# A change to a kernel

A Trainium2 kernel in raw Bass. Each change is traced through the code before it is run; then its result is given, and at the end why.

## The inputs

From the reference program:

~~~python
kernel_name = 'mk_gnn_ffn_d1_gnn_r8_6b59af'
~~~

The reference program's inputs, by name, type and shape:

~~~text
x: float32 [1250, 512]
src: int32 [20000]
dst: int32 [20000]
L0_gnn_Wq: float32 [512, 2048]
L0_gnn_bq: float32 [2048]
L0_gnn_Wk: float32 [512, 2048]
L0_gnn_bk: float32 [2048]
L0_gnn_Wv: float32 [512, 2048]
L0_gnn_bv: float32 [2048]
L0_gnn_Wskip: float32 [512, 2048]
L0_gnn_bskip: float32 [2048]
L0_gnn_Wlin: float32 [2048, 512]
L0_gnn_blin: float32 [512]
L0_gnn_gamma: float32 [512]
L0_gnn_beta: float32 [512]
L0_ffn_and_w1: float32 [160, 160]
L0_ffn_and_b1: float32 [160]
L0_ffn_and_w2: float32 [160, 160]
L0_ffn_and_b2: float32 [160]
L0_ffn_or_w1: float32 [160, 160]
L0_ffn_or_b1: float32 [160]
L0_ffn_or_w2: float32 [160, 160]
L0_ffn_or_b2: float32 [160]
L0_ffn_xor_w1: float32 [160, 160]
L0_ffn_xor_b1: float32 [160]
L0_ffn_xor_w2: float32 [160, 160]
L0_ffn_xor_b2: float32 [160]
~~~

## The kernel

This version passes the check below. Parts that the changes do not touch are left out, as marked.

~~~python
from contextlib import ExitStack
import numpy as np
import concourse.bass as bass
from concourse import mybir
F32 = mybir.dt.float32
F32R = mybir.dt.float32r
BF16 = mybir.dt.bfloat16
F16 = mybir.dt.float16
I32 = mybir.dt.int32
U16 = mybir.dt.uint16
U8 = mybir.dt.uint8
ALU = mybir.AluOpType
ACT = mybir.ActivationFunctionType
AX_X = mybir.AxisListType.X
N = 1250
E = 20000
D = 512
H = 4
P = 128
R = 128
NT = -(-N // R)
ER = 125
ET = E // ER
KC = D // P
# ... lines 25 to 28 left out
NS = -(-N // P)
# ... lines 30 to 33 left out
LAST_ROWS = N - (NS - 1) * P
SPARE = 2 * ER
RESULTS = 3
RING = 13
MARGIN = 2
SCALE = 1.0 / float(np.sqrt(D))
MASKED = 1.0e30
# ... lines 41 to 46 stand in the diff
FEAT_ROWS = 3 * OPS * ROW_FEAT
Z_LOW = 80
ROUND = 12582912.0
LO_HI_OUT = 80
G_PROD, M_PROD, K_PROD = range(3)
LAST_G = 3 * (H - 1)
# ... lines 53 to 89 left out
def graph_layer(nc, x, src, dst, weights, bias_cols, blin, gamma, beta, mlp_w1, mlp_w2, mlp_b2, out):
    mats = nc.dram_tensor("products", [2 * H, P, 2, KC, D], F32).ap()
    regrouped = nc.dram_tensor("regrouped", [2, P, Q, NS * QR], F32).ap()
    with ExitStack() as ctx:
        at = [(nc.sbuf_base + 511) // 512 * 512]
        sizes = {F32: 4, F32R: 4, I32: 4, BF16: 2, F16: 2, U16: 2}
        def put(name, shape, dt):
            t = nc.alloc_sbuf_tensor_at(name, shape, dt, offset=at[0])
            at[0] += (int(np.prod(shape[1:])) * sizes[dt] + 31) // 32 * 32
            return t
        def sem(name):
            return ctx.enter_context(nc.semaphore(name))
        xT_at = at[0]
        xT = [put(f"xT_{s}", [P, KC, XW], F32R) for s in ("hi", "lo")]
        first_at = at[0]
        count = put("count", [P, NT, PLANES * NP], U16)
        aside_at = first_at + (NT - X_ASIDE) * PLANES * NP * 2
        acc_at = at[0]
        acc = put("acc", [P, NT, D], F32)
# ... lines 109 to 125 left out
        nib_id = put("nib_id", [P, 16], F32)
# ... lines 127 to 136 left out
        at[0] = (at[0] + 511) // 512 * 512
        arena = at[0]
        opnd = [[put(f"opnd{i}_{s}", [P, KC, D], F32R) for s in ("hi", "lo")] for i in range(4)]
        stage = [put(f"stage{i}", [P, KC, D], F32) for i in range(2)]
        prod_parts = put("prod_parts", [P, 2, KC, D], F32R)
        prod = [prod_parts[:, s] for s in range(2)]
        ring_at = at[0]
# ... lines 144 to 148 left out
        edge_p_at = at[0]
# ... lines 150 to 166 left out
        rows = stage[0][0:4, 2, :]
        cd_rows = stage[1][0:2 * H].rearrange("p k n -> p (k n)")[:, 0:XW]
        assert at[0] <= nc.sbuf_usable_end, at[0] - nc.sbuf_usable_end
        at[0] = ring_at
        srow_bc = put("srow_bc", [P, D], F32)
        assert at[0] <= ring_at + 2 * RING * NP, at[0] - ring_at
        at[0] = edge_p_at
        vrow_bc = put("vrow_bc", [P, D], F32)
        assert at[0] <= edge_p_at + 2 * 4 * ET + 4 * NP, at[0] - edge_p_at
        at[0] = xT_at
        early = [put(f"early{i}", [P, KC, D], F32) for i in range(2)]
        assert at[0] <= first_at, at[0] - first_at
        at[0] = (aside_at + 31) // 32 * 32
        x_aside = put("x_aside", [P, X_ASIDE, D], F32)
        assert at[0] <= acc_at, at[0] - acc_at
        at[0] = first_at
        feat3 = put("feat3", [P, 3, OPS, ROW_FEAT], F32R)
        featT = put("featT", [FEAT_ROWS, R], F32R)
# ... lines 185 to 190 stand in the diff
        mbuf = put("mbuf", [P, 2, KC, D], F32R)
        gbuf = put("gbuf", [P, 2, KC, D], F32R)
        tT = put("tT", [P, 2, KC, T_SLOTS, P], F32R)
        pT = put("pT", [P, 2, NS, P], F32R)
        y = put("y", [P, 2, NS, D], F32R)
        maskb = put("maskb", [P, N], BF16)
        prob = [put(f"prob{i}", [P, XW], F32) for i in range(2)]
        whole = put("whole", [P, Q, NS, QR], F32)
        assert at[0] <= nc.sbuf_usable_end, at[0] - nc.sbuf_usable_end
        at[0] = arena
        gamma_bc = put("gamma_bc", [P, D], F32)
        beta_bc = put("beta_bc", [P, D], F32)
        w2_bc = put("w2_bc", [P, OPS * HID], F32)
        w1_parts = put("w1_parts", [FEAT_ROWS, 2, OPS * HID], F32R)
        b2_bc = put("b2_bc", [P, OPS], F32)
        xres = [put(f"xres{i}", [P, D], F32) for i in range(2)]
        centred = put("centred", [P, D], F32)
        tail_end = at[0]
        at[0] = tail_end - 2 * 4 * D
        w1_raw = put("w1_raw", [FEAT_ROWS, 2, OPS * HID], F32)
# ... lines 211 to 216 stand in the diff
        ps_r = ctx.enter_context(nc.psum_tensor("ps_r", [P, 2, BANK], F32))
        wbank = [ps_t[:, 0, :], ps_t[:, 1, :], ps_o[:, :], ps_r[:, 0, :]]
        ps_brow = ps_r[0:4, 1, :]
        ps_uv = ps_s[0:2 * H, BANK:3 * BANK].rearrange("p (a n) -> p a n", a=2)
        ps_uvT = [ps_s[:, BANK * (1 + a):BANK * (1 + a) + KC * 2 * H] for a in range(2)]
        ps_bcast = [ps_s[0:R, 2 * BANK:3 * BANK], ps_r[0:R, 1, :]]
        ps_cd = ps_s[0:R, 0:NT * 2 * H].rearrange("p (t s h) -> p t h s", s=2, h=H)
        ps_cc = ps_s[0:R, NT * 2 * H:NT * 2 * H + H]
        ps_total = ps_s[0:1, BANK:BANK + NT * SUMS]
        s_bits, s_top, s_nib = small[0:R, 0:64], small[0:R, 64:68], small[0:R, 68:72]
        s_w = [small[0:R, 72 + OPS * i:72 + OPS * i + OPS] for i in range(2)]
        s_gate = [small[0:R, 78 + i:79 + i] for i in range(2)]
        s_b2 = [small[0:R, 80 + i:81 + i] for i in range(2)]
        s_act, s_flag, s_part = small[0:R, 82:83], small[0:R, 83:86], small[0:R, 86:89]
# ... lines 231 to 237 stand in the diff
        early_in = [sem(f"early_in{i}") for i in range(2)]
        prod_out = [sem(f"prod_out{i}") for i in range(KC)]
        dve_step, pool_step, tail_step = sem("dve_step"), sem("pool_step"), sem("tail_step")
        ids_ready, consts_ready = sem("ids_ready"), sem("consts_ready")
        hi_ready = [sem(f"hi_ready{i}") for i in range(2)]
        split_ready = [sem(f"split_ready{i}") for i in range(2)]
# ... lines 244 to 261 left out
        rot_done, rot_hi, rot_free = sem("rot_done"), sem("rot_hi"), sem("rot_free")
# ... lines 263 to 267 left out
        stored, whole_in = sem("stored"), sem("whole_in")
        out_ps, acc_ready = sem("out_ps"), sem("acc_ready")
        h_mean, h_square, h_rstd = sem("h_mean"), sem("h_square"), sem("h_rstd")
        xb_ready, res_ready = sem("xb_ready"), sem("res_ready")
        z_mean, z_square, z_rstd, z_scale = sem("z_mean"), sem("z_square"), sem("z_rstd"), sem("z_scale")
        rows_marked, w1_ready = sem("rows_marked"), sem("w1_ready")
# ... lines 274 to 280 stand in the diff
        def feat_bank(t):
# ... lines 282 to 287 stand in the diff
            return early[n - 2] if n in (2, 3) else stage[n % 2]
        def last_use(n):
            h, m = divmod(n, 5)
            return 3 * h + (0, 0, 1, 2, 2)[m]
        t_jobs = {2: [(1, 0), (1, 1)], 3: [(1, 2), (1, 3)], 5: [(2, 0)], 7: [(2, 1)]}
        next_jobs = {NT: [(0, 0), (0, 1)], NT + 1: [(0, 2), (0, 3)]}
# ... lines 294 to 303 left out
        LAST_T = fill["t", t_jobs[7][-1]]
# ... lines 305 to 322 left out
        def rot(h, local):
            return 4 + 20 * h + local
        @block.sync
        def _(sp):
            for k in range(KC):
                for n in range(2):
                    sp.dma_start(stage[n][:, k, :], weights[n][0][:, k, :]).then_inc(first_in[n][k], 16)
            sp.dma_start(bcol[:], bias_cols).then_inc(bias_in, 16)
            for n in (3, 2):
                sp.dma_start(early[n - 2][:], weights[n][0]).then_inc(early_in[n - 2], 16)
            for i, ends in enumerate((src, dst)):
                for a, w in EDGE_ROWS:
                    sp.dma_start(edge_i[a:a + w, i, :], ends[a:a + w, :]).then_inc(edges_in, 16)
            full = R * (NT - 1)
            x_tiles = x[0:full, :].rearrange("(t p) n -> p t n", p=R)
            sp.dma_start(x_aside[:], x_tiles[:, 0:X_ASIDE, :]).then_inc(x_in, 16)
            sp.dma_start(acc[:, X_ASIDE:NT - 1, :], x_tiles[:, X_ASIDE:NT - 1, :]).then_inc(x_in, 16)
            sp.wait_ge(pads_ready, 1)
            sp.dma_start(acc[0:LAST_ROWS, NT - 1, :], x[full:N, :]).then_inc(x_in, 16)
            for n in range(4, 5 * H):
                if n < 6:
                    sp.wait_ge(first_lo, 2 * KC)
                else:
                    sp.wait_ge(split_ready[n % 2], n // 2 - 1)
                sp.dma_start(stage[n % 2][:], weights[n % 5][n // 5]).then_inc(stage_in[n % 2], 16)
            sp.wait_ge(onehot_used, uses_before(NT, 0))
            sp.dma_start(srow_bc[0:R, :], blin.partition_broadcast(R)).then_inc(blin_in, 16)
            sp.wait_ge(prod_done, 12 * H)
            for i in range(KC):
                sp.wait_ge(prod_out[i], 32 * H)
            sp.dma_start(gbuf[:].bitcast(F32), mats[0]).then_inc(g_in, 16)
            sp.dma_start(mbuf[:].bitcast(F32), mats[1]).then_inc(m_in, 16)
            def regroup(h, d):
                n = NT * h + d
                sp.wait_ge(turned, n + 1)
                to = regrouped[d % 2].rearrange("(r a) q c -> q a r c", r=Q)
                for q in range(Q):
                    part = prob[1][QR * q:QR * q + QR, :].rearrange("p (r c) -> p r c", r=Q)
                    sp.dma_start(to[q], part).then_inc(stored, 16)
                sp.wait_ge(stored, 16 * Q * (n + 1))
                sp.wait_ge(pt_free, 2 * n + 1)
                sp.dma_start(whole[:].rearrange("p q k b -> p (q k b)"),
                             regrouped[d % 2].rearrange("p q c -> p (q c)")).then_inc(whole_in, 16)
            with sp.Fori(0, H - 1) as h:
                for d in range(NT):
                    regroup(h, d)
                    if d == 1:
                        sp.wait_ge(rot_done, rot(h, LAST_Y + 1))
                        sp.dma_start(mbuf[:].bitcast(F32), mats[bass.ds(2 * h + 3, 1)][0]).then_inc(m_in, 16)
                    if d == 7:
                        sp.wait_ge(rot_done, rot(h, LAST_T + 1))
                        sp.dma_start(gbuf[:].bitcast(F32), mats[bass.ds(2 * h + 2, 1)][0]).then_inc(g_in, 16)
            for d in range(2):
                regroup(H - 1, d)
            sp.wait_ge(rot_done, rot(H - 1, LAST_Y + 1))
            sp.dma_start(gamma_bc[0:R, :], gamma.partition_broadcast(R)).then_inc(tail_in, 16)
            sp.dma_start(beta_bc[0:R, :], beta.partition_broadcast(R)).then_inc(tail_in, 16)
            sp.dma_start(w2_bc[0:R, :], mlp_w2.partition_broadcast(R)).then_inc(tail_in, 16)
            sp.dma_start(b2_bc[0:R, :], mlp_b2.partition_broadcast(R)).then_inc(tail_in, 16)
# ... lines 382 to 391 stand in the diff
                if d >= 4:
                    store(d - 4)
                if d < NT - 1:
                    regroup(H - 1, d)
# ... lines 396 to 403 stand in the diff
        @block.gpsimd
        def _(pool):
            nc.gpsimd.iota(node_id[0:ER, :], [[1, XW]], base=0, channel_multiplier=0,
                           allow_small_or_imprecise_dtypes=True).then_inc(ids_ready, 1)
            nc.gpsimd.memset(ones[:], 1.0).then_inc(pool_step, 1)
            nc.gpsimd.memset(ident[:], 0.0).then_inc(pool_step, 1)
# ... lines 410 to 418 left out
            nc.gpsimd.iota(nib_id[0:R, :], [[1, 16]], base=int(ROUND), channel_multiplier=0,
# ... lines 420 to 429 left out
            def link(ins):
                steps[0] += 1
                ins.then_inc(pool_step, 1)
                pool.wait_ge(pool_step, steps[0])
            def factors(t, ready):
                link(nc.gpsimd.tensor_scalar(veps[0:R, t], mv[0:R, t, 1], EPS, None, ALU.add))
                link(nc.gpsimd.tensor_tensor(rstd[0:R, t], veps[0:R, t], eps_pow[0:R, t], ALU.pow))
                link(nc.gpsimd.tensor_tensor(nmr[0:R, t], mv[0:R, t, 0], rstd[0:R, t], ALU.mult))
                nc.gpsimd.tensor_scalar(nmr[0:R, t], nmr[0:R, t], -1.0, None, ALU.mult).then_inc(ready, 1)
# ... lines 439 to 446 left out
            link(nc.gpsimd.memset(row_mask[:, 0:1], 1.0))
            for base, way in ((-OPS * ROW_FEAT, 1), (2 * OPS * ROW_FEAT - 1, -1)):
                link(nc.gpsimd.affine_select(out=row_mask[:, 0:1], in_=row_mask[:, 0:1], compare_op=ALU.is_ge,
                                             fill=0.0, base=base, pattern=[[0, 1]], channel_multiplier=way))
            nc.gpsimd.tensor_scalar(row_mask[:, 1:2], row_mask[:, 0:1], -1.0, 1.0, ALU.mult,
                                    ALU.add).then_inc(rows_marked, 1)
            def inverse_spread(t, square, ready):
                link(nc.gpsimd.tensor_scalar(veps[0:R, t:t + 1], stats[0:R, t, square:square + 1], 1.0 / D, EPS,
                                             ALU.mult, ALU.add))
                nc.gpsimd.tensor_tensor(rstd[0:R, t:t + 1], veps[0:R, t:t + 1], eps_pow[0:R, t:t + 1],
                                        ALU.pow).then_inc(ready, 1)
            def h_factor(t):
                pool.wait_ge(h_square, t + 1)
                inverse_spread(t, 1, h_rstd)
            def z_factors(t):
# ... lines 462 to 464 left out
                nc.gpsimd.tensor_scalar(stats[0:R, t, 4:5], rstd[0:R, t:t + 1], 1.0, None, ALU.add)
                nc.gpsimd.tensor_scalar(nmr[0:R, t:t + 1], mv[0:R, t, 1:2], rstd[0:R, t:t + 1], -1.0,
                                        ALU.mult, ALU.mult).then_inc(z_scale, 1)
            def choice(t):
                z, w = z_low[t % 2], s_w[t % 2]
                pool.wait_ge(z_low_ready, t + 1)
                link(nc.gpsimd.tensor_scalar(s_flag, z[0:R, 1:4], 0.5, None, ALU.is_gt))
                nc.gpsimd.tensor_copy(w[:, 0:1], s_flag[:, 0:1])
                link(nc.gpsimd.tensor_scalar(s_act, s_flag[:, 0:1], -1.0, 1.0, ALU.mult, ALU.add))
                link(nc.gpsimd.tensor_tensor(w[:, 1:2], s_act, s_flag[:, 1:2], ALU.mult))
                nc.gpsimd.tensor_tensor(w[:, 2:3], s_act, w[:, 1:2], ALU.subtract).then_inc(choice_ready, 1)
# ... lines 476 to 515 stand in the diff
                for n in operands(p):
                    if n % 2 == odd:
                        if n == 3:
                            act.wait_ge(diag_ready, 1)
                        elif n == 2:
                            act.wait_ge(early_in[odd], 16)
                        else:
# ... lines 523 to 542 left out
            def save_product_hi(p, i):
                h, kind = divmod(p, 3)
                if kind == K_PROD:
                    if h == 0:
                        act.wait_ge(prod_done, 4 * p + i + 1)
                        act.wait_ge(prod_free, 4 * p + i)
                        nc.scalar.activation(acc[:, i, :], wbank[bank_of("P", p, i)], ACT.Copy).then_inc(prod_free, 1)
                    if h == H - 1:
                        act.wait_ge(prod_free, 4 * p + i + 1)
                        act.wait_ge(prod_out[i], 32 * H)
                        nc.scalar.activation(prod[0][:, i, :], acc[:, i, :], ACT.Copy).then_inc(prod_hi, 1)
# ... lines 554 to 595 left out
            def rotating_hi(h, local, kind, a):
                r = rot(h, local)
                act.wait_ge(rot_done, r + 1)
# ... lines 599 to 628 left out
            def h_squares(t):
                act.wait_ge(acc_ready, NT * H + t + 1)
                nc.scalar.activation(mv[0:R, t, 0:1], stats[0:R, t, 0:1], ACT.Copy, scale=1.0 / D).then_inc(h_mean, 1)
                act.wait_ge(h_mean, t + 1)
                nc.scalar.activation(junk[0:R, :], acc[0:R, t, :], ACT.Square, scale=-1.0, bias=mv[0:R, t, 0:1],
                                     accum_out=stats[0:R, t, 1:2]).then_inc(h_square, 1)
            def z_squares(t):
                act.wait_ge(res_ready, t + 1)
                nc.scalar.activation(mv[0:R, t, 1:2], stats[0:R, t, 2:3], ACT.Copy, scale=1.0 / D).then_inc(z_mean, 1)
                act.wait_ge(z_mean, t + 1)
                nc.scalar.activation(junk[0:R, :], acc[0:R, t, :], ACT.Square, scale=-1.0, bias=mv[0:R, t, 1:2],
                                     accum_out=stats[0:R, t, 3:4]).then_inc(z_square, 1)
            def scale_rows(t):
                act.wait_ge(z_scale, t + 1)
                act.wait_ge(z_low_ready, t + 1)
                nc.scalar.activation(acc[0:R, t, :], acc[0:R, t, :], ACT.Identity, scale=stats[0:R, t, 4:5],
                                     bias=nmr[0:R, t:t + 1]).then_inc(o_scaled, 1)
# ... lines 646 to 673 left out
            def last_head(h):
                for t in range(NT - 2):
                    rotating_hi(h, t, "y", t)
                for d in range(NT):
# ... lines 678 to 692 left out
                    if d >= 2:
                        h_squares(d - 2)
                        z_squares(d - 2)
                last_high(h, 0)
                last_high(h, 1)
                scale_rows(NT - 3)
# ... lines 699 to 708 stand in the diff
                head(h)
            last_head(H - 1)
        @block.vector
        def _(dve):
            steps = [0]
            def link(ins):
                steps[0] += 1
                ins.then_inc(dve_step, 1)
                dve.wait_ge(dve_step, steps[0])
            def split_lo(p, odd):
                for n in operands(p):
                    if n % 2 == odd:
                        dve.wait_ge(hi_ready[odd], n // 2)
                        nc.vector.tensor_tensor(opnd[n % 4][1][:], raw(n)[:], opnd[n % 4][0][:].bitcast(F32),
                                                ALU.subtract).then_inc(split_ready[odd], 1)
            def onehots(some):
                for t in some:
# ... lines 726 to 729 left out
                    nc.vector.tensor_scalar(onehot_src[i][0:ER, 0:NP], node_id[0:ER, 0:NP],
                                            edge_p[0:ER, 0, t:t + 1], edge_p[0:ER, 1, t:t + 1],
                                            ALU.is_equal, ALU.mult)
                    a, w = R * windows_of(t)[0], R * len(windows_of(t))
                    nc.vector.tensor_scalar(onehot_dst[i][0:ER, 0:w], node_id[0:ER, a:a + w],
                                            edge_f[0:ER, 1, t:t + 1], None,
                                            ALU.is_equal).then_inc(onehot_ready, 1)
# ... lines 737 to 743 left out
            def skip_lo(i):
                dve.wait_ge(prod_hi, 8 * H + i + 1)
                nc.vector.tensor_tensor(prod[1][:, i, :], acc[:, i, :], prod[0][:, i, :].bitcast(F32),
                                        ALU.subtract).then_inc(ksplit_ready, 1)
            def save_product(p, some):
                h, kind = divmod(p, 3)
                for i in some:
# ... lines 751 to 753 left out
                    if kind == K_PROD:
                        a = acc[:, i, :]
                        nc.vector.tensor_tensor(a, wbank[bank_of("P", p, i)], a, ALU.add).then_inc(prod_free, 1)
                        continue
                    dve.wait_ge(prod_hi, 4 * (2 * h + kind) + i + 1)
                    ins = nc.vector.tensor_tensor(prod[1][:, i, :], wbank[bank_of("P", p, i)], prod[0][:, i, :].bitcast(F32),
                                                  ALU.subtract)
                    ins.then_inc(prod_free, 1)
            def edge_places():
                dve.wait_ge(edges_in, 32 * len(EDGE_ROWS))
                dve.wait_ge(ids_ready, 1)
                link(nc.vector.tensor_copy(edge_f[0:ER], edge_i[0:ER]))
                source, place = edge_f[0:ER, 0, :], at_plane[0:ER, :]
                link(nc.vector.tensor_scalar(place, source, -float(NP // 2), 1.0 / NP, ALU.add, ALU.mult))
                link(nc.vector.tensor_scalar(place, place, ROUND, None, ALU.add))
                link(nc.vector.tensor_scalar(place, place, ROUND, None, ALU.subtract))
                nc.vector.scalar_tensor_tensor(out=edge_p[0:ER, 0, :], in0=place, scalar=-float(NP), in1=source,
                                               op0=ALU.mult, op1=ALU.add)
                link(nc.vector.tensor_scalar(weight_i[0:ER, :], place, 4 * 2.0 ** 23, ONE_BITS, ALU.mult, ALU.add))
# ... lines 773 to 782 left out
            def turned_lo(t):
                dve.wait_ge(xt_hi, t + 1)
                nc.vector.tensor_tensor(xT[1][:, :, R * t:R * t + R],
                                        wbank[bank_of("T", t)].rearrange("p (k r) -> p k r", k=KC),
                                        xT[0][:, :, R * t:R * t + R].bitcast(F32),
                                        ALU.subtract).then_inc(xt_free, 1)
# ... lines 789 to 792 left out
            nc.vector.memset(acc[LAST_ROWS // 32 * 32:P, NT - 1, :], 0.0).then_inc(pads_ready, 1)
            for k in range(KC):
                for n in range(2):
                    dve.wait_ge(first_hi, 2 * k + n + 1)
                    nc.vector.tensor_tensor(opnd[n][1][:, k, :], stage[n][:, k, :], opnd[n][0][:, k, :].bitcast(F32),
                                            ALU.subtract).then_inc(first_lo, 1)
            dve.wait_ge(early_in[1], 16)
            dve.wait_ge(consts_ready, 1)
            for k in range(KC):
                diagonal = early[1][:, k, P * k:P * k + P]
                ins = nc.vector.tensor_tensor(diagonal, diagonal, ident[:], ALU.add)
# ... lines 804 to 806 left out
            for b in range(4):
# ... lines 808 to 814 left out
                link(nc.vector.tensor_copy(hi, both))
                link(nc.vector.tensor_tensor(lo, both, hi.bitcast(F32), ALU.subtract))
            link(nc.vector.tensor_tensor(bprod[:], bcol[:, 0, :], bcol[:, 1, :], ALU.mult))
            nc.vector.tensor_reduce(bsum[:], bprod[:].rearrange("p (h k) -> p h k", h=H), AX_X,
                                    ALU.add).then_inc(bias_parts, 1)
            split_lo(1, 1)
            for job in JOBS:
# ... lines 822 to 829 left out
                if p == LAST_G + 2 and i == 0:
                    dve.wait_ge(uvT_done, 1)
                    link(nc.vector.tensor_reduce(g0[:].rearrange("p h k -> p k h"), ps_uvT[1].rearrange(
                        "p (k h s) -> p k h s", k=KC, s=2), AX_X, ALU.add))
                    link(nc.vector.tensor_reduce(u_full[:], ps_uvT[0].rearrange("p (k h s) -> p k h s", k=KC, s=2),
                                                 AX_X, ALU.add))
                    link(nc.vector.tensor_copy(u_parts[:, :, 0, :], u_full[:]))
                    nc.vector.tensor_tensor(u_parts[:, :, 1, :], u_full[:], u_parts[:, :, 0, :].bitcast(F32),
                                            ALU.subtract).then_inc(g0_ready, 1)
# ... lines 839 to 854 left out
                if p == 3 * H - 1:
                    if i == 1:
                        dve.wait_ge(brow_done, 1)
                        nc.vector.tensor_copy(rows, ps_brow).then_inc(brow_saved, 1)
# ... lines 859 to 869 left out
            link(nc.vector.tensor_reduce(cd[0:R], ps_cd, AX_X, ALU.add))
            nc.vector.tensor_tensor(cd[0:R], cd[0:R], cconst[0:R, :].unsqueeze(1).broadcast_to([R, NT, H]),
                                    ALU.add).then_inc(cd_ready, 1)
            dve.wait_ge(total_done, 1)
            link(nc.vector.tensor_reduce(bytesum[:], ps_total.rearrange("p (t b) -> p b t", b=SUMS), AX_X,
                                         ALU.add))
            nc.vector.tensor_scalar(bytesum[:, SUMS - 1:], bytesum[:, SUMS - 1:], 1.0e6, None,
                                    ALU.mult).then_inc(pt_free, 1)
            dve.wait_ge(pt_free, 1)
            link(nc.vector.tensor_reduce(total[:], bytesum[:], AX_X, ALU.add))
            link(nc.vector.tensor_scalar(total[:], total[:], float(E), None, ALU.not_equal))
# ... lines 881 to 884 left out
            nc.vector.tensor_tensor(srow_bc[0:R, :], ps_bcast[1], srow_bc[0:R, :],
                                    ALU.add).then_inc(bcast_saved, 1)
            link(nc.vector.tensor_reduce(rowsum[0:R, :], planesum[0:R, :, 0:SUMS - 1], AX_X, ALU.add))
            dve.wait_ge(total_ready, 1)
            missed = dve.value_load(total_i[0:1, 0:1], min_val=0, max_val=1)
            with dve.If(missed > 0):
                for d in range(NT):
                    def rows_again(t):
                        nc.vector.tensor_scalar(again_src[0:ER, :], node_id[0:ER, 0:N],
                                                edge_f[0:ER, 0, bass.ds(t, 1)], None, ALU.is_equal)
                        nc.vector.tensor_scalar(onehot_dst[0][0:ER, 0:R], node_id[0:ER, R * d:R * d + R],
                                                edge_f[0:ER, 1, bass.ds(t, 1)], None,
                                                ALU.is_equal).then_inc(again_ready, 1)
# ... lines 898 to 902 left out
                    nc.vector.tensor_reduce(rowsum[0:R, d:d + 1], ps_s[0:R, 0:N], AX_X, ALU.add)
# ... lines 904 to 908 left out
            for t in range(NT):
                dve.wait_ge(skip_done, t + 1)
                bank = ps_o[0:R, :] if t % 2 == 0 else ps_r[0:R, 0, :]
                nc.vector.scalar_tensor_tensor(out=acc[0:R, t, :], in0=vrow_bc[0:R, :], scalar=has[0:R, t:t + 1],
                                               in1=bank, op0=ALU.mult, op1=ALU.add).then_inc(skip_free, 1)
                dve.wait_ge(skip_free, t + 1)
                nc.vector.tensor_tensor(acc[0:R, t, :], acc[0:R, t, :], srow_bc[0:R, :],
                                        ALU.add).then_inc(acc_ready, 1)
            def rotating_lo(h, local, kind, a):
                dve.wait_ge(rot_hi, rot(h, local) + 1)
                if kind == "y":
                    nc.vector.tensor_tensor(y[:, 1, a, :], ps_r[:, local % 2, :],
                                            y[:, 0, a, :].bitcast(F32), ALU.subtract).then_inc(rot_free, 1)
# ... lines 922 to 924 left out
                for j, c in enumerate(parts):
                    ins = nc.vector.scalar_tensor_tensor(
                        out=t_slice(1, c, g), in0=t_bank(local, g, j),
                        scalar=g0_col(head, c), in1=t_slice(0, c, g).bitcast(F32),
                        op0=ALU.add, op1=ALU.subtract)
                ins.then_inc(rot_free, 1)
            def peaks(h, d):
# ... lines 932 to 937 left out
                nc.vector.tensor_tensor_reduce(at_prob, ps_s[0:R, 0:N], maskb[0:R, :], 1.0, -0.1 * MASKED,
                                               ALU.subtract, ALU.max, top[0:R, d:d + 1]).then_inc(top_ready, 1)
                dve.wait_ge(top_ready, n + 2)
                nc.vector.tensor_tensor(shift[0:R, d:d + 1], top[0:R, d:d + 1], cd_col(h, d),
                                        ALU.add).then_inc(shift_ready, 1)
                dve.wait_ge(shift_ready, n + 1)
                nc.vector.tensor_scalar(nbias[0:R, d:d + 1], cd_col(h, d), shift[0:R, d:d + 1],
                                        SCALE, ALU.subtract, ALU.mult).then_inc(nbias_ready, 1)
            def weigh(h, d):
                n = NT * h + d
                dve.wait_ge(exp_done, n + 1)
                nc.vector.tensor_tensor_reduce(at_prob, at_prob, count[0:R, d, 0:N], 1.0, 0.0, ALU.mult, ALU.add,
# ... lines 950 to 961 left out
            def half_low(h, d, g):
                a, b = HALVES[g]
                dve.wait_ge(pt_hi, 2 * (NT * h + d) + g + 1)
                nc.vector.tensor_tensor(pT[:, 1, a:b, :].rearrange("p k (q b) -> p k q b", q=Q),
                                        whole[:, :, a:b, :].rearrange("p q k b -> p k q b"),
                                        pT[:, 0, a:b, :].rearrange("p k (q b) -> p k q b", q=Q).bitcast(F32),
                                        ALU.subtract).then_inc(pt_free, 1)
# ... lines 969 to 971 left out
            def last_low(h, g):
                a, b = HALVES[g]
                dve.wait_ge(pt_hi, 2 * (NT * h + NT - 1) + g + 1)
                nc.vector.tensor_tensor(pT[:, 1, a:b, :].rearrange("p k r -> p (k r)"), ps_s[:, P * a:P * b],
                                        pT[:, 0, a:b, :].rearrange("p k r -> p (k r)").bitcast(F32),
                                        ALU.subtract).then_inc(pt_free, 1)
            def add_out(h, d, last):
# ... lines 979 to 982 left out
                nc.vector.scalar_tensor_tensor(out=acc[0:R, d, :], in0=out_bank(d, last)[0:R, :], scalar=zinv[0:R, d:d + 1],
                                               in1=acc[0:R, d, :], op0=ALU.mult, op1=ALU.add,
# ... lines 985 to 990 left out
            def split_w1():
# ... lines 992 to 996 left out
                chain(nc.vector.tensor_tensor(w1_raw[:], w1_raw[:], w1_parts[:].bitcast(F32), ALU.subtract))
                chain(nc.vector.tensor_scalar(w1_parts[:], w1_parts[:].bitcast(F32), row_mask[:, 1:2], None,
                                              ALU.mult))
                nc.vector.scalar_tensor_tensor(out=w1_parts[:], in0=w1_raw[:], scalar=row_mask[:, 0:1],
                                               in1=w1_parts[:].bitcast(F32), op0=ALU.mult,
                                               op1=ALU.add).then_inc(w1_ready, 1)
            def centre(t):
                dve.wait_ge(h_mean, t + 1)
                if t:
                    dve.wait_ge(res_ready, t)
                chain(nc.vector.scalar_tensor_tensor(out=centred[0:R, :], in0=acc[0:R, t, :], scalar=mv[0:R, t, 0:1],
                                                     in1=gamma_bc[0:R, :], op0=ALU.subtract, op1=ALU.mult))
            def residual(t):
# ... lines 1010 to 1016 stand in the diff
                dve.wait_ge(z_rstd, t + 1)
                nc.vector.tensor_scalar(z[0:R, :], acc[0:R, t, 0:Z_LOW], mv[0:R, t, 1:2], rstd[0:R, t:t + 1],
                                        ALU.subtract, ALU.mult).then_inc(z_low_ready, 1)
                dve.wait_ge(z_low_ready, t + 1)
                flags = z[0:R, 1:4].unsqueeze(1)
                chain(nc.vector.scalar_tensor_tensor(out=s_bits, in0=z[0:R, 16:80], scalar=0.5,
                                                     in1=bits_w[0:R, :], op0=ALU.is_gt, op1=ALU.mult))
                nc.vector.tensor_copy(feats[0:R, 0:2, 4:10].rearrange("p s (r f) -> p s r f", r=2),
                                      flags.unsqueeze(1).broadcast_to([R, 2, 2, 3]))
                chain(nc.vector.tensor_reduce(s_top, s_bits.rearrange("p (g j) -> p g j", g=4), AX_X, ALU.max))
                chain(nc.vector.tensor_scalar(s_nib, s_top, -1.0, 16.0, ALU.mult, ALU.add))
                nc.vector.tensor_tensor(feats[0:R, 2, 4:10].rearrange("p (r f) -> p r f", r=2),
                                        flags.broadcast_to([R, 2, 3]),
                                        feats[0:R, 0, 4:10].rearrange("p (r f) -> p r f", r=2).bitcast(F32),
                                        ALU.subtract)
                chain(nc.vector.scalar_tensor_tensor(out=feats[0:R, 0:2, 0:4],
# ... lines 1033 to 1038 stand in the diff
                nc.vector.tensor_tensor(feat3[0:R],
# ... lines 1040 to 1045 stand in the diff
                    nc.vector.scalar_tensor_tensor(out=ps_hid[r], in0=ps_hid[r], scalar=0.0, in1=w2_bc[0:R, :],
                                                   op0=ALU.max, op1=ALU.mult,
                                                   accum_out=s_sel[t % 2][:, r:r + 1]).then_inc(hid_free, 1)
            def results(t):
                sel_ = s_sel[t % 2]
                dve.wait_ge(hid_free, 2 * (t + 1))
                dve.wait_ge(gate_ready, t + 1)
                chain(nc.vector.tensor_scalar(sel_, sel_, s_b2[t % 2], 0.0, ALU.add, ALU.max))
                chain(nc.vector.tensor_scalar(sel_, sel_, 15.0, ROUND, ALU.min, ALU.add))
                for r in range(2):
                    ins = nc.vector.tensor_scalar(hot[:, 16 * r:16 * r + 16], nib_id[0:R, :],
                                                  sel_[:, r:r + 1], s_gate[t % 2], ALU.is_equal, ALU.mult)
                chain(ins)
# ... lines 1059 to 1065 stand in the diff
            def head(h):
                for t in range(NT - 2):
                    rotating_lo(h, t, "y", t)
                for d in range(NT + 2):
                    if d < NT:
                        peaks(h, d)
# ... lines 1072 to 1078 left out
                        add_out(h, d - 2, False)
                    if 0 <= d - 1 < NT:
                        whole_low(h, d - 1)
            def last_head(h):
                for t in range(NT - 2):
                    rotating_lo(h, t, "y", t)
# ... lines 1085 to 1091 stand in the diff
                        rotating_lo(h, local, "t", (g, half, h))
                    if d < 2:
                        rotating_lo(h, fill["y", NT - 2 + d], "y", NT - 2 + d)
                    if d >= 2:
                        add_out(h, d - 2, True)
                    if d >= 1:
                        whole_low(h, d - 1)
                    if d == 2:
                        split_w1()
                        dve.wait_ge(w1_ready, 1)
                    if d >= 2:
                        centre(d - 2)
                        residual(d - 2)
                    if d >= 3:
# ... lines 1106 to 1112 stand in the diff
                half_low(h, NT - 2, 1)
                centre(NT - 3)
                dots(NT - 4)
# ... lines 1116 to 1135 stand in the diff
                head(h)
            last_head(H - 1)
        @block.tensor
        def _(pe):
            def mm3(out_, a, b, start, stop):
                nc.tensor.matmul(out_, a[0], b[0], start=start, stop=False)
# ... lines 1142 to 1186 left out
            def uv_parts(h, wq, wk):
                if h == 0:
                    pe.wait_ge(bias_parts, 1)
                for a, (w, b) in enumerate(((wq, 1), (wk, 0))):
                    for k in range(KC):
                        at = 2 * H * (KC * h + k)
                        for s in range(2):
                            ins = nc.tensor.matmul(ps_uv[:, a, :], bpad[:, b, at:at + 2 * H], w[s][:, k, :],
# ... lines 1195 to 1253 left out
            nc.tensor.matmul(ps_bcast[0], sel[:, 0, :], rows, start=True, stop=True)
            nc.tensor.matmul(ps_bcast[1], sel[:, 1, :], rows, start=True, stop=True).then_inc(bcast_done, 1)
# ... lines 1256 to 1286 left out
            def score_side(h, local, g, part_, first=False):
                r = rot(h, local)
# ... lines 1289 to 1297 left out
                ins.then_inc(rot_done, 1)
            def values(h, local, t):
                pe.wait_ge(rot_free, rot(h, local) - 1)
# ... lines 1301 to 1303 left out
                ins.then_inc(rot_done, 1)
            def scores(h, d, cols):
                n = NT * h + d
                if cols[0] == 0:
                    pe.wait_ge(top_ready, n + 1)
                    if d == 0:
                        pe.wait_ge(rot_free, rot(h, 0))
                    if d in (4, 8):
                        pe.wait_ge(rot_free, rot(h, fill["t", t_jobs[d - 1][-1]] + 1))
# ... lines 1313 to 1325 left out
            def hidden(t):
                pe.wait_ge(w1_ready, 1)
                pe.wait_ge(featT_ready, t + 1)
                for r in range(2):
                    if t:
                        pe.wait_ge(hid_free, 2 * t + r - 1)
# ... lines 1332 to 1340 left out
            def outputs(h, d, last=False, turns={}, hids={}):
# ... lines 1342 to 1345 left out
                if d == 0:
                    pe.wait_ge(rot_free, rot(h, LAST_Y + 1))
# ... lines 1348 to 1358 left out
            pe.wait_ge(g_in, 16)
# ... lines 1360 to 1366 left out
            def head(h):
                pe.wait_ge(m_in, 16 * (h + 1))
                for t in range(NT - 2):
                    values(h, t, t)
                for d in range(NT + 2):
                    if d < NT:
                        scores(h, d, [0, 1, 2])
                    for local, g, part_ in side_fills(False, d):
                        if g == 0:
                            pe.wait_ge(g_in, 16 * (h + 2))
# ... lines 1377 to 1381 left out
            def last_head(h):
                pe.wait_ge(m_in, 16 * (h + 1))
# ... lines 1384 to 1407 left out
def kernel(**inputs):
# ... lines 1409 to 1412 left out
    def rows_first(w):
        return np.ascontiguousarray(w.reshape(H, KC, P, D).transpose(0, 2, 1, 3))
# ... lines 1415 to 1444 left out
    out = nc.dram_tensor("out_0", (N, D), F32, kind="ExternalOutput").ap()
# ... lines 1446 to 1448 left out
    return r.results[0]["out_0"]
~~~

## The check

Each version is built for the chip and then run in the instruction-level simulator with its race detector on. The run must end, and the outputs must be finite and agree with the reference within bounds. A version can fail by a data race, a semaphore race, a deadlock, NaN or inf, wrong values, a read of memory that it has not written, or a refusal by the build. The simulator fills memory that was never written with NaN and refuses most reads of bytes that still belong to an earlier tile.

## Change 1, to the kernel above

~~~diff
--- before.py
+++ after.py
@@ -41,6 +41,7 @@
 EPS = 1e-5
 BANK = 512
 HID = 160
+BY_POOL = NT - 2
 FEAT = 6
 OPS = 3
 ROW_FEAT = 2 * FEAT
@@ -185,6 +186,7 @@
         feats = put("feats", [P, 3, ROW_FEAT], F32R)
         z_low = [put(f"z_low{i}", [P, Z_LOW], F32) for i in range(2)]
         junk = put("junk", [P, D], BF16)
+        hot_pool = put("hot_pool", [P, 32], F32)
         assert at[0] <= first_at + 2 * 2 * PLANES * NP, at[0] - first_at
         at[0] = arena
         tail_at = at[0]
@@ -211,6 +213,8 @@
         assert at[0] <= tail_end
         at[0] = tail_end
         assert at[0] <= arena + 2 * KC * D * 4, at[0] - arena
+        at[0] = arena + 2 * KC * D * 4
+        xres_last = put("xres_last", [P, D], F32)
         ps_s = ctx.enter_context(nc.psum_tensor("ps_s", [P, 3 * BANK], F32))
         ps_t = ctx.enter_context(nc.psum_tensor("ps_t", [P, 2, BANK], F32))
         ps_o = ctx.enter_context(nc.psum_tensor("ps_o", [P, BANK], F32))
@@ -231,7 +235,7 @@
         s_sel, hot = [small[0:R, 90 + 2 * i:92 + 2 * i] for i in range(2)], small[0:R, 96:128]
         x_in, edges_in, bias_in, tail_in = sem("x_in"), sem("edges_in"), sem("bias_in"), sem("tail_in")
         blin_in = sem("blin_in")
-        g_in, m_in, xres_in, out_done = sem("g_in"), sem("m_in"), [sem(f"xres_in{i}") for i in range(2)], sem("out_done")
+        g_in, m_in, xres_in, out_done = sem("g_in"), sem("m_in"), [sem(f"xres_in{i}") for i in range(3)], sem("out_done")
         stage_in = [sem(f"stage_in{i}") for i in range(2)]
         first_in = [[sem(f"first_in{n}_{k}") for k in range(KC)] for n in range(2)]
         first_hi, first_lo, diag_ready = sem("first_hi"), sem("first_lo"), sem("diag_ready")
@@ -274,7 +278,8 @@
         z_low_ready, choice_ready, gate_ready = sem("z_low_ready"), sem("choice_ready"), sem("gate_ready")
         feat_ready, featT_done, featT_ready = sem("feat_ready"), sem("featT_done"), sem("featT_ready")
         hid_done, hid_free = sem("hid_done"), sem("hid_free")
-        o_scaled, o_ready = sem("o_scaled"), sem("o_ready")
+        last_cleared = sem("last_cleared")
+        o_scaled, o_ready, o_pool = sem("o_scaled"), sem("o_ready"), sem("o_pool")
         block = ctx.enter_context(nc.Block())
         ps_feat = ps_s[0:FEAT_ROWS, NS * P:NS * P + R]
         ps_hid = [ps_t[0:R, r, 0:OPS * HID] for r in range(2)]
@@ -282,6 +287,8 @@
             return ps_o[0:FEAT_ROWS, 0:R] if t >= NT - 3 else ps_feat
         def out_bank(d, last):
             return ps_r[:, d - (NT - 2), :] if last and d >= NT - 2 else ps_o[:, :]
+        def x_row(t):
+            return xres_last if t == NT - 1 else xres[t % 2]
         def x_tile(t):
             return x_aside[0:R, t, :] if t < X_ASIDE else acc[0:R, t, :]
         def raw(n):
@@ -382,10 +389,14 @@
             sp.dma_start(w1_raw[:], mlp_w1).then_inc(tail_in, 16)
             def load_x(t):
                 rows = min(R, N - R * t)
-                sp.dma_start(xres[t % 2][0:rows, :], x[R * t:R * t + rows, :]).then_inc(xres_in[t % 2], 16)
+                sp.dma_start(x_row(t)[0:rows, :],
+                             x[R * t:R * t + rows, :]).then_inc(xres_in[2 if t == NT - 1 else t % 2], 16)
             def store(t):
                 rows = min(R, N - R * t)
-                sp.wait_ge(o_ready, t + 1)
+                if t == BY_POOL:
+                    sp.wait_ge(o_pool, 1)
+                else:
+                    sp.wait_ge(o_ready, t + 1 if t < BY_POOL else t)
                 sp.dma_start(out[R * t:R * t + rows, :], acc[0:rows, t, :]).then_inc(out_done, 16)
             load_x(0)
             for d in range(2, NT):
@@ -396,8 +407,12 @@
                 if d == 2:
                     sp.wait_ge(w1_ready, 1)
                     load_x(1)
-                sp.wait_ge(res_ready, d - 1)
-                load_x(d)
+                if d < NT - 1:
+                    sp.wait_ge(res_ready, d - 1)
+                    load_x(d)
+                if d == NT - 2:
+                    sp.wait_ge(last_cleared, 1)
+                    load_x(NT - 1)
             for t in range(NT - 4, NT):
                 store(t)
             sp.wait_ge(out_done, 16 * NT)
@@ -476,40 +491,61 @@
             def gates(t):
                 z, w, gate, b2 = z_low[t % 2], s_w[t % 2], s_gate[t % 2], s_b2[t % 2]
                 pool.wait_ge(choice_ready, t + 1)
-                link(nc.gpsimd.tensor_tensor(s_act, w[:, 2:3], s_flag[:, 2:3], ALU.mult))
-                link(nc.gpsimd.tensor_tensor(s_act, s_act, w[:, 2:3], ALU.subtract))
-                nc.gpsimd.tensor_tensor(s_part, w, b2_bc[0:R, :], ALU.mult)
+                nc.gpsimd.tensor_scalar(s_act, s_flag[:, 2:3], w[:, 2:3], w[:, 2:3], ALU.mult, ALU.subtract)
                 nc.gpsimd.tensor_scalar(gate, z[0:R, 0:1], 0.5, 2.0, ALU.is_ge, ALU.mult)
-                link(nc.gpsimd.tensor_scalar(s_act, s_act, 1.0, None, ALU.add))
-                nc.gpsimd.tensor_tensor(gate, s_act, gate, ALU.mult)
-                link(nc.gpsimd.tensor_tensor(b2, s_part[:, 0:1], s_part[:, 1:2], ALU.add))
-                nc.gpsimd.tensor_tensor(b2, b2, s_part[:, 2:3], ALU.add).then_inc(gate_ready, 1)
+                link(nc.gpsimd.tensor_tensor(s_part, w, b2_bc[0:R, :], ALU.mult))
+                nc.gpsimd.tensor_scalar(gate, s_act, 1.0, gate, ALU.add, ALU.mult)
+                nc.gpsimd.tensor_scalar(b2, s_part[:, 0:1], s_part[:, 1:2], s_part[:, 2:3], ALU.add,
+                                        ALU.add).then_inc(gate_ready, 1)
+            def results(t):
+                sel_ = s_sel[t % 2]
+                pool.wait_ge(hid_free, 2 * (t + 1))
+                pool.wait_ge(gate_ready, t + 1)
+                link(nc.gpsimd.tensor_scalar(sel_, sel_, s_b2[t % 2], 0.0, ALU.add, ALU.max))
+                link(nc.gpsimd.tensor_scalar(sel_, sel_, 15.0, ROUND, ALU.min, ALU.add))
+                for r in range(2):
+                    ins = nc.gpsimd.tensor_scalar(hot_pool[0:R, 16 * r:16 * r + 16], nib_id[0:R, :],
+                                                  sel_[:, r:r + 1], s_gate[t % 2], ALU.is_equal, ALU.mult)
+                link(ins)
+                pool.wait_ge(o_scaled, t + 1)
+                o = acc[0:R, t, LO_HI_OUT:LO_HI_OUT + 32]
+                nc.gpsimd.tensor_tensor(o, o, hot_pool[0:R, :], ALU.add).then_inc(o_pool, 1)
             def add_beta(t):
-                pool.wait_ge(xres_in[t % 2], 16 * (t // 2 + 1))
-                xb = xres[t % 2][0:R, :]
+                if t == NT - 1:
+                    pool.wait_ge(xres_in[2], 16)
+                else:
+                    pool.wait_ge(xres_in[t % 2], 16 * (t // 2 + 1))
+                xb = x_row(t)[0:R, :]
                 nc.gpsimd.tensor_tensor(xb, xb, beta_bc[0:R, :], ALU.add).then_inc(xb_ready, 1)
             add_beta(0)
             for d in range(2, NT):
+                if d == NT - 2:
+                    pool.wait_ge(rot_done, rot(H - 1, LAST_T + 1))
+                    pool.wait_ge(z_scale, NT - 4)
+                    nc.gpsimd.memset(xres_last[LAST_ROWS // 32 * 32:P, :], 0.0).then_inc(last_cleared, 1)
+                    pool.wait_ge(last_cleared, 1)
                 if d >= 3:
                     choice(d - 3)
                     gates(d - 3)
                 if d > 2:
                     add_beta(d - 1)
                 h_factor(d - 2)
+                if d == NT - 1:
+                    add_beta(NT - 1)
                 z_factors(d - 2)
                 if d == 2:
                     add_beta(1)
             choice(NT - 3)
             gates(NT - 3)
             h_factor(NT - 2)
-            add_beta(NT - 1)
             z_factors(NT - 2)
+            h_factor(NT - 1)
             choice(NT - 2)
             gates(NT - 2)
-            h_factor(NT - 1)
             z_factors(NT - 1)
             choice(NT - 1)
             gates(NT - 1)
+            results(NT - 2)
         @block.scalar
         def _(act):
             def split_hi(p, odd):
@@ -699,10 +735,10 @@
                 h_squares(NT - 2)
                 feat_copy(NT - 3)
                 z_squares(NT - 2)
+                h_squares(NT - 1)
                 scale_rows(NT - 2)
+                z_squares(NT - 1)
                 feat_copy(NT - 2)
-                h_squares(NT - 1)
-                z_squares(NT - 1)
                 scale_rows(NT - 1)
                 feat_copy(NT - 1)
             with act.Fori(0, H - 1) as h:
@@ -1010,7 +1046,7 @@
                 dve.wait_ge(h_rstd, t + 1)
                 dve.wait_ge(xb_ready, t + 1)
                 nc.vector.scalar_tensor_tensor(out=acc[0:R, t, :], in0=centred[0:R, :], scalar=rstd[0:R, t:t + 1],
-                                               in1=xres[t % 2][0:R, :], op0=ALU.mult, op1=ALU.add,
+                                               in1=x_row(t)[0:R, :], op0=ALU.mult, op1=ALU.add,
                                                accum_out=stats[0:R, t, 2:3]).then_inc(res_ready, 1)
             def features(t):
                 z = z_low[t % 2]
@@ -1033,6 +1069,7 @@
                                                      in0=s_top.unsqueeze(1).broadcast_to([R, 2, 4]), scalar=0.0,
                                                      in1=s_nib.unsqueeze(1).broadcast_to([R, 2, 4]),
                                                      op0=ALU.is_gt, op1=ALU.mult))
+            def choose(t):
                 dve.wait_ge(choice_ready, t + 1)
                 if t:
                     dve.wait_ge(featT_done, t)
@@ -1040,6 +1077,9 @@
                                         feats[0:R].bitcast(F32).unsqueeze(2).broadcast_to([R, 3, OPS, ROW_FEAT]),
                                         s_w[t % 2].unsqueeze(1).unsqueeze(3).broadcast_to([R, 3, OPS, ROW_FEAT]),
                                         ALU.mult).then_inc(feat_ready, 1)
+            def chosen_features(t):
+                features(t)
+                choose(t)
             def dots(t):
                 for r in range(2):
                     dve.wait_ge(hid_done, 2 * t + r + 1)
@@ -1059,7 +1099,7 @@
                 dve.wait_ge(o_scaled, t + 1)
                 o = acc[0:R, t, LO_HI_OUT:LO_HI_OUT + 32]
                 nc.vector.tensor_tensor(o, o, hot, ALU.add).then_inc(o_ready, 1)
-                dve.wait_ge(o_ready, t + 1)
+                dve.wait_ge(o_ready, t + 1 if t < BY_POOL else t)
             for c in range(KC):
                 rotating_lo(0, c - KC, "t", (0, c, 0))
             link(nc.vector.memset(prob[0][:, N:XW], 0.0))
@@ -1085,7 +1125,7 @@
                 for d in range(NT - 1):
                     peaks(h, d)
                     if d >= 3:
-                        features(d - 3)
+                        chosen_features(d - 3)
                     weigh(h, d)
                     turn(h, d)
                     for local, g, half in side_fills(True, d):
@@ -1106,7 +1146,7 @@
                         dots(d - 3)
                         results(d - 3)
                 peaks(h, NT - 1)
-                features(NT - 4)
+                chosen_features(NT - 4)
                 weigh(h, NT - 1)
                 half_low(h, NT - 2, 0)
                 add_out(h, NT - 3, True)
@@ -1116,20 +1156,20 @@
                 residual(NT - 3)
                 results(NT - 4)
                 last_low(h, 0)
-                features(NT - 3)
+                chosen_features(NT - 3)
                 add_out(h, NT - 2, True)
                 last_low(h, 1)
                 centre(NT - 2)
                 residual(NT - 2)
                 dots(NT - 3)
-                features(NT - 2)
+                results(NT - 3)
                 add_out(h, NT - 1, True)
                 centre(NT - 1)
-                results(NT - 3)
+                features(NT - 2)
                 residual(NT - 1)
+                choose(NT - 2)
+                chosen_features(NT - 1)
                 dots(NT - 2)
-                features(NT - 1)
-                results(NT - 2)
                 dots(NT - 1)
                 results(NT - 1)
             with dve.Fori(0, H - 1) as h:
~~~

### Trace

1. The hunks in order.
 - Constants: `BY_POOL = NT - 2` = 8 (NT = 10, H = 4, LAST_ROWS = 98).
 - SBUF: `hot_pool` [P,32] F32 (128 bytes) after `junk`; `xres_last` [P,512] F32 (2048 bytes) at `arena + 16384`.
 - Semaphores: a third `xres_in`, `last_cleared`, `o_pool`; new helper `x_row`.
 - SP: tile 9 loads into `xres_last`; store waits are renumbered.
 - Pool: `gates` is fused; `results(8)`, a memset and `add_beta(9)` are added or moved; `h_factor(9)` is earlier.
 - ACT: `h_squares(9)` and `z_squares(9)` move earlier.
 - DVE: `features` is split into `features` and `choose`; the tail is reordered; `results(8)` is removed.

2. Space for `hot_pool`. From `first_at`: feat3 432→448, featT 512, feats 144→160, z_low 640, junk 1024, total 2784; with `hot_pool` 2912. The limit is 4*PLANES*NP. `count[0:R, d, 0:N]` needs PLANES*NP ≥ 1250, so the limit is at least 5000. The bytes belonged to count slot 1, whose last read is `weigh(3,1)`; `hot_pool` is first written after `hid_free` 18, which DVE posts far later. Closed.

3. Whose bytes does `xres_last` take? `at[0] = arena` precedes `mbuf` (2*4*512*4 = 16384 bytes), so `gbuf` starts at arena+16384, and `xres_last` is its first 2048 bytes. The printed last reload of `gbuf` is in the loop at h = 2, and its reload guard is `rot_done, rot(h, LAST_T + 1)`. Pool waits for the same count with h = 3, 64+LAST_T+1, before its memset. `next_jobs` serve the next head and there is none after head 3. Free at that point.

4. Is every byte of `xres_last` written before it is read? The memset covers partitions 96..127 and posts `last_cleared`; SP waits for it, then the DMA writes rows 0..97. `add_beta(9)` waits `xres_in[2]` ≥ 16 and reads all 128 rows. The SP DMA over rows 0..95 inherits the `rot_done` order through `last_cleared`. `xres_in[0]` now counts tiles 0,2,4,6,8 (80 for t=8) and `xres_in[1]` tiles 1,3,5,7 (64 for t=7), which match `16*(t//2+1)`. All written, all ordered.

5. Can the Pool wait at d=8 stall? At d=7 Pool ran `z_factors(5)`, whose square needs `residual(5)`. DVE runs that at d=7 after `rotating_lo` for the d=7 fill, which holds LAST_T. So `rot_done` is already there. `z_scale` ≥ 6 is met by tiles 0..5. No stall.

6. SP order. d=8: store(4) (`o_ready` 5), regroup, `res_ready` 7, load_x(8), `last_cleared`, load_x(9). `residual(6)` is in DVE d=8 and needs `add_beta(6)` and `h_factor(6)`, neither of which needs tile 9. Pool at d=9 runs add_beta(8), h_factor(7), add_beta(9), so `xb_ready` still counts tiles in order 0..9. No cycle.

7. Result counts. DVE runs `results` for 0..7 and 9: nine `o_ready` increments. store(7) waits 8, store(9) waits 9, store(8) waits `o_pool` 1. The DVE self-wait for t=9 is 9. The counts agree.

8. Fused `gates`. s_act = f*w2 − w2, gate = (s_act+1)*gate, b2 = p0+p1+p2: the same formulas. All operands are in SBUF and fp32, so Pool may use them, and two pointer scalars share a dtype, as the Trainium skill requires for the Vector engine's tensor-scalar form. The `link` on `s_part` waits for a later Pool instruction than the writes of `s_act` and `gate`. Is that enough across Q7 cores? The Trainium skill's hazard on GPSIMD concerns partitions another core wrote; each operand here is per partition. The removed code likewise left a gate write before a link, and here each core handles its own share in turn. Closed.

9. Pool `results(8)`. It waits `hid_free` 18 (both dots of tile 8), `gate_ready` 9 and `o_scaled` 9. `s_b2[0]` and `s_gate[0]` come from gates(8); gates(9) writes index 1. `s_sel[0]` is not rewritten by dots(9). `nib_id` was written on Pool. Each dependent step is linked, and `o_pool` is attached to the final add. No operand is in PSUM. Clean.

10. Parity buffers on the new DVE tail: residual(8), dots(7), results(7), add_out(9), centre(9), features(8), residual(9), choose(8), features(9), choose(9), dots(8), dots(9), results(9). features(8) overwrites `z_low[0]` after results(6) waited `gate_ready` 7; features(9) overwrites `z_low[1]` after results(7) waited `gate_ready` 8. gates(9) overwrites `s_b2[1]` after features(9), hence after results(7). `feats`: features(8), choose(8), features(9) in that order. `feat3` in choose(9) waits `featT_done` 9. All hold.

11. Cross-engine cycle in the tail?
 - ACT h_squares(9) needs add_out(9).
 - Pool z_factors(8) needs z_squares(8), ahead of h_squares(9) on ACT; Pool h_factor(9) then needs h_squares(9).
 - DVE features(8) needs `z_rstd` 9; ACT scale_rows(8) needs features(8) and z_factors(8).
 - DVE residual(9) needs h_factor(9), which stands before choice(8); then ACT z_squares(9) runs.
 - Pool choice(8) gives choose(8), then feat_copy(8); z_factors(9) gives features(9), and choice(9) gives choose(9).
 - dots(8) lets Pool results(8) finish.
 Each wait points backwards.

12. PE order is left out. Does choose(8) after add_out(9) cycle? Only if PE transposes the tile 8 features before finishing outputs(9). Those lines are not printed. The old code let features(8) precede add_out(9), so it does not exclude that order; nothing printed shows it. For tile 9, old dots(8) preceded features(9), so PE must run hidden(8) before transposing tile 9. That order still protects `featT` and bank `ps_o` with choose(9) earlier.

13. ACT moves: h_squares(9) touches column 9 of `mv` and `stats`, while scale_rows(8) uses column 8. `junk` stays on ACT alone. scale_rows(8) still waits `z_low_ready` 9, so `acc[8,0:80]` is read by features(8) before scaling, and `o_scaled` rises in tile order.

14. Nothing printed fails. The riskiest new access is the Pool memset and DMA into `xres_last` over `gbuf`; its overlap with `gbuf` is closed by `pool.wait_ge(rot_done, rot(H - 1, LAST_T + 1))` and SP's wait on `last_cleared`. The residual doubt is the unseen PE order around outputs(9), which would show as a deadlock. The forecast is a pass.

Verdict before the run: it passes the check (chance of passing: 82 in 100).

### Result

The version passed the check. It also gave the right result on a Trainium2 chip.

## Why change 1 passed

A near version read memory that it had not written, or went out of bounds:

~~~text
RuntimeError: Attempt to read data for sbuf tensor xres_last_163 (id: 120) accessed memory that's potentially conflicting with
  - gbuf_146 (line 98, 
~~~

From that version to this one:

~~~diff
--- before.py
+++ after.py
@@ -279,4 +279,5 @@
         feat_ready, featT_done, featT_ready = sem("feat_ready"), sem("featT_done"), sem("featT_ready")
         hid_done, hid_free = sem("hid_done"), sem("hid_free")
+        last_cleared = sem("last_cleared")
         o_scaled, o_ready, o_pool = sem("o_scaled"), sem("o_ready"), sem("o_pool")
         block = ctx.enter_context(nc.Block())
@@ -411,5 +412,5 @@
                     load_x(d)
                 if d == NT - 2:
-                    sp.wait_ge(rot_done, rot(H - 1, LAST_T + 1))
+                    sp.wait_ge(last_cleared, 1)
                     load_x(NT - 1)
             for t in range(NT - 4, NT):
@@ -519,4 +520,9 @@
             add_beta(0)
             for d in range(2, NT):
+                if d == NT - 2:
+                    pool.wait_ge(rot_done, rot(H - 1, LAST_T + 1))
+                    pool.wait_ge(z_scale, NT - 4)
+                    nc.gpsimd.memset(xres_last[LAST_ROWS // 32 * 32:P, :], 0.0).then_inc(last_cleared, 1)
+                    pool.wait_ge(last_cleared, 1)
                 if d >= 3:
                     choice(d - 3)
~~~

The place most likely to break is the last residual tile. Tile 9 has 1250 − 9·128 = 98 rows, so `load_x(NT - 1)` writes partitions 0..97 of `xres_last`, while `add_beta(NT - 1)` reads `x_row(t)[0:R, :]`, all 128. `xres_last` lies at `arena + 2 * KC * D * 4`, the first 2048 bytes per partition of `gbuf`. Partitions 98..127 would therefore still hold `gbuf` data.

`nc.gpsimd.memset(xres_last[LAST_ROWS // 32 * 32:P, :], 0.0)` writes partitions 96..127 first. SP's `sp.wait_ge(last_cleared, 1)` puts the load after it, so rows 96 and 97 end with real data. Before the memset, Pool waits `rot_done` at `rot(H - 1, LAST_T + 1)`.

The near version waited for that same count on SP, then only loaded. Its message names a read of `xres_last` conflicting with `gbuf`. The reading instruction is not printed; likely it is `add_beta(9)`, the first full-height read. The differing lines add coverage of partitions 98..127. The deciding rule, that the simulator refuses most reads of bytes that still belong to an earlier tile, comes from the message and the stated check. The chip gave the right result for the passing version; the near version on a chip is not run.

The trace in hindsight. The forecast was right. Step 4 decided it: memset over 96..127, DMA over 0..97, read of 128 rows, all ordered; step 3 found the `gbuf` overlap. 

Step 2's "count slot 1" rests on the unprinted PLANES*NP, and step 5 on the left-out `side_fills`. Step 12's PE order around `outputs(9)` was an open doubt; the pass settles that no deadlock arises there.

To carry over. When a partial last tile moves to a fresh buffer laid over an older one, compare the rows its load writes with the rows its readers take, and check that the remainder is cleared under the new name, after the old tile's last use and before the load.
